# A change to a kernel

A Trainium2 kernel in raw Bass. Each change is traced through the code before it is run; then its result is given, and at the end why.

## The inputs

The reference program's inputs, by name, type and shape:

~~~text
L0_attn_x: float32 [8, 512, 128]
L0_attn_wq1: float32 [64, 64]
L0_attn_bq1: float32 [64]
L0_attn_wk1: float32 [64, 64]
L0_attn_bk1: float32 [64]
L0_attn_wv1: float32 [64, 64]
L0_attn_bv1: float32 [64]
L0_attn_wo1: float32 [64, 64]
L0_attn_bo1: float32 [64]
L0_attn_wq2: float32 [64, 64]
L0_attn_bq2: float32 [64]
L0_attn_wk2: float32 [64, 64]
L0_attn_bk2: float32 [64]
L0_attn_wv2: float32 [64, 64]
L0_attn_bv2: float32 [64]
L0_attn_wo2: float32 [64, 64]
L0_attn_bo2: float32 [64]
L0_attn_g1: float32 [64]
L0_attn_be1: float32 [64]
L0_attn_g2: float32 [64]
L0_attn_be2: float32 [64]
L0_attn_w_ff1: float32 [512, 128]
L0_attn_b_ff1: float32 [512]
L0_attn_w_ff2: float32 [128, 512]
L0_attn_b_ff2: float32 [128]
L0_attn_g_ff: float32 [128]
L0_attn_be_ff: float32 [128]
L0_ffn_Wg: float32 [128, 16]
L0_ffn_w1: float32 [16, 128, 512]
L0_ffn_w2: float32 [16, 512, 128]
L1_attn_Wq: float32 [128, 128]
L1_attn_Wk: float32 [128, 128]
L1_attn_Wv: float32 [128, 128]
L1_attn_Wo: float32 [128, 128]
L1_ffn_gate_w: float32 [8, 128]
L1_ffn_gate_b: float32 [8]
L1_ffn_w0: float32 [8, 256, 128]
L1_ffn_b0: float32 [8, 256]
L1_ffn_w1: float32 [8, 256, 128]
L1_ffn_b1: float32 [8, 256]
L1_ffn_w2: float32 [8, 128, 256]
L1_ffn_b2: float32 [8, 128]
~~~

## The kernel

This version passes the check below. Parts that the changes do not touch are left out, as marked.

~~~python
import math
from contextlib import ExitStack
import numpy as np
import concourse.bass as bass
from concourse import mybir
F32, BF16 = mybir.dt.float32, mybir.dt.bfloat16
U32, I32 = mybir.dt.uint32, mybir.dt.int32
ALU = mybir.AluOpType
ACT = mybir.ActivationFunctionType
AX = mybir.AxisListType
P = 128
NB, S, D = 8, 512, 128
QT = S // P
NT = NB * QT
# ... lines 15 to 17 left out
STRIP = 64
PARTS = 6
ROW_ALIBI = PARTS * HD
ROW_SHIFT = ROW_ALIBI + 3
ROW_END = ROW_SHIFT + 2
VW = 32
SCALE = 1.0 / math.sqrt(HD)
EPS = 1e-5
MASK = -1.0e30
BIG = 3.0e38
E0, F0 = 16, 512
CAP = NB * S // E0
FC0 = F0 // P
E1, F1, TOP = 8, 256, 2
FC1 = F1 // P
SLOTS1 = 2 * P
CT1 = SLOTS1 // P
TILES1 = NB * S * TOP // SLOTS1 + E1
FILLS = NB * S // SLOTS1
PACK1 = 2 * F1 + FC1 * D + 2 * FC1 + D
C_IDENT = 0
C_HOLT = C_IDENT + P
N_HOLT = QT * (QT + 1) // 2
C_BEFORE = C_HOLT + N_HOLT * P
C_MASK_QK = C_BEFORE + P
C_MASK_KQ = C_MASK_QK + P
C_EXP0 = C_MASK_KQ + P
C_EXP1 = C_EXP0 + E0
C_FILL = C_EXP1 + E1
C_DUMP = C_FILL + FILLS
C_TILE = C_DUMP + NT
C_END = C_TILE + TILES1
def holt_block(st, tt):
    return st * QT - st * (st - 1) // 2 + tt - st
def constants():
    c = np.zeros((P, C_END), np.float32)
    n = np.arange(P)
    c[:, C_IDENT:C_IDENT + P] = np.eye(P)
    c[:, C_BEFORE:C_BEFORE + P] = n[:, None] < n[None, :]
    row, col = n[:, None] % STRIP, n[None, :STRIP]
    c[:, C_MASK_QK:C_MASK_QK + P] = np.where(n[None, :] > n[:, None], MASK, 0)
    c[:, C_MASK_KQ:C_MASK_KQ + STRIP] = MASK
    c[:, C_MASK_KQ + STRIP:C_MASK_KQ + P] = np.where(col < row, MASK, 0)
    c[:, C_EXP0:C_EXP0 + E0] = np.arange(E0) - E0
    c[:, C_EXP1:C_EXP1 + E1] = np.arange(E1) - E1
    c[:, C_FILL:C_FILL + FILLS] = SLOTS1 * np.arange(FILLS)
    c[:, C_DUMP:C_DUMP + NT] = E0 * CAP + P * np.arange(NT)[None, :] + n[:, None]
    c[:, C_TILE:C_TILE + TILES1] = np.arange(TILES1)
    alpha, beta = 0.1, 0.1
    level, trend = np.zeros(S), np.zeros(S)
    level[0] = 1.0
    rows = [level]
    for t in range(1, S):
        x = np.zeros(S)
        x[t] = 1.0
        new = alpha * x + (1 - alpha) * (level + trend)
        trend = beta * (new - level) + (1 - beta) * trend
        level = new
        rows.append(level)
    holt = np.stack(rows, 1)
    for st in range(QT):
        for tt in range(st, QT):
            at = C_HOLT + holt_block(st, tt) * P
            c[:, at:at + P] = holt[st * P:(st + 1) * P, tt * P:(tt + 1) * P]
    return c
def alibi():
    base = 2.0 ** (-8.0 / H)
    slopes = np.array([np.float32(base ** i) for i in range(1, H + 1)], np.float32)
    order = [2 * g + j for j in range(2) for g in range(NG)]
    return (slopes[order][:, None] * (np.arange(S) - S // 2)[None, :].astype(np.float32)).astype(np.float32)
class Tally:
    def __init__(self, adds):
        self.adds, self.n = adds, {}
    def at(self, name):
        return self.n.get(name, 0)
    def step(self, step):
        for name, k in self.adds(step).items():
            self.n[name] = self.n.get(name, 0) + k
def wait(eng, sem, value):
    if value > 0:
# ... lines 98 to 104 stand in the diff
PLACES = 32
FROM_CHIP = 3
BANKS, RING, MAX_BANK, SUM_BANK, MISC_BANK = 8, 3, 3, 6, 7
MISC = {
    0: {0: [("zTa", 2)], 1: [("ln3a", -2), ("zT", 2)], 2: [("shift", 0, 1)], 3: [("ln3b", -2), ("norm", -1, QT - 1)], 4: [("q", 2)],
        5: [("onT", -1)], 6: [("k", 2)], 7: [("proj", -1)], 8: [("pmom", -1, 0), ("v", 1), ("load", 3)], 9: [("pmom", -1, 1), ("x2T", -2)],
        10: [("ln1", -1), ("z", 1)], 11: [("logits", -2)], 12: [("gather", -1), ("norm", 0, 0)], 16: [("yT", -1), ("fetch", 2, 0)],
        17: [("ff1", -1, 0)], 18: [("ff1", -1, 1)], 19: [("norm", 0, 1)], 20: [("ff1", -1, 2)], 21: [("ff1", -1, 3)],
        22: [("shift", 1, 0)], 23: [("gate", -1), ("ff2a", -1)], 24: [("ff2", -1)], 25: [("tanh", -1), ("fmom", -1, 0)], 26: [("fmom", -1, 1)],
        27: [("ln2", -1), ("norm", 0, 2), ("gz", -1)], 29: [("mix", -1)], 31: [("store", -1)]},
    1: {0: [("zT", 2)], 2: [("shift", 0, 1)], 4: [("norm", -1, QT - 1)], 6: [("q", 2)], 8: [("k", 2)], 9: [("onT", -1)],
        11: [("v", 1)], 13: [("norm", 0, 0)], 15: [("proj", -1)], 18: [("fetch", 2, 0)], 19: [("shift", 1, 0)], 21: [("norm", 0, 1)],
        29: [("norm", 0, 2)]},
# ... lines 118 to 124 stand in the diff
}
def mixed(d, load, *at):
    places = {}
    for place, name in zip((load, *at), ("loadx", "gather", "gate", "tanh", "gz", "mix", "store")):
        if place is not None:
            places.setdefault(place, []).append((name, d))
    return places
def merged(*tables):
    places = {}
    for table in tables:
        for place, steps in table.items():
            places.setdefault(place, []).extend(steps)
    return places
def sends(lo, *places):
    table = {}
    for t, place in enumerate(places, lo):
        table.setdefault(place, []).append(("send", 0, t))
    return table
def routed(g, choose, count, ends, slots, weigh, table):
    return merged(*({place: [("choose", 0, (g, part))]} for part, place in enumerate(choose)), {count: [("count", 0, g), ("place", 0, (g, 0))]},
                  {ends: [("place", 0, (g, 1))]}, {slots: [("place", 0, (g, 2))]}, {weigh: [("weigh", 0, g)]}, {table: [("place", 0, (g, 3))]})
EXTRA = {
    -2: {5: [("rstd0", 0, 2)], 7: [("rstd0", 0, 3)], **{8 + i: [("gates", 0, i)] for i in range(NB + 1)}},
    -1: {0: [("choose0", 0, 0)], 2: [("choose0", 0, 1)], 4: [("count0", 0)], 5: [("scan0", 0), ("wide", 0)], 9: [("fold", 0)], 14: [("slots0", 0)], 17: [("weigh0", 0)],
         18: [("send0", 0, 0)], 24: [("send0", 0, 1)]},
    0: {8: [("send0", 0, 2)], 16: [("send0", 0, 3)], 26: [("positions", 0)]},
    2: {24: [("masks", 0)]},
    NB - 3: routed(0, (13, 15, 18, 21), 25, 29, 30, 28, 31),
# ... lines 153 to 161 stand in the diff
    if layer == 0:
        (quad, kt), c = divmod(i // 4, QT), i % 4
        return c % 2, (), [(2 * quad + c // 2, kt, 0, S, 0)]
    quad, e = divmod(i, 10)
    slot, j = 2 * quad + e % 4 // 2, e % 2
    if e < 4:
        return j, (0,), [(slot, 0, 0, S, 0)]
    if e < 8:
        return j, (0, 3), [(slot, 1, P, S, 0), (slot, 3, 3 * P, S, 3 * P)]
    return j, (0, 2), [(2 * quad + k, 2, 2 * P, S, 2 * P * k) for k in range(2)]
def max_unit(i, layer):
    half, r = divmod(i, UNITS[layer] // 2)
    if layer == 0:
        slot, r = divmod(r, 2 * QT)
        return half, 1 - r % 2, [(QT * half + slot, r // 2, 0, S, 0)]
    quad, e = divmod(r, 10)
    j, first = 1 - e % 2, QT * half + 2 * quad
    slot = first + e % 4 // 2
    if e < 4:
        return half, j, [(slot, 3, 0, S, 0)]
    if e < 8:
        return half, j, [(slot, 2, 0, 3 * P, 0), (slot, 0, 0, P, 3 * P)]
    return half, j, [(first + k, 1, 0, 2 * P, 2 * P * k) for k in range(2)]
def sums_of(layer):
    if layer == 0:
        return {4 * g + 3: g for g in range(H)}
    return {10 * u + last: 3 * u + k for u in range(QUADS) for k, last in enumerate((3, 7, 9))}
def ends_quad(group, layer):
    return (group + 1) % (QT if layer == 0 else 3) == 0
def plan(b):
    def live(d):
        return 0 <= b + d < STREAM
    def layer(d):
        return min(b + d, STREAM - 1) // NB
    steps = []
    def add(name, d, arg=0):
        steps.append((name, d, arg, layer(d)))
    def misc(place):
        for k in range(2):
            for step in ({NB: LAST0, ROUTE1: NEXT1}.get(b, MISC[0]) if k == 0 else MISC[1]).get(place, []):
                if not live(step[1]) or layer(step[1]) != k or step[0] == "load" and b + step[1] < FROM_CHIP:
                    continue
                if step[0] == "fetch":
                    fetch(*step[1:])
                else:
                    add(*step)
        for step in EXTRA.get(b, {}).get(place, []):
            add(*step)
    def fetch(d, half):
        add("fetch", d, (half, NB <= b + d < NB + 2))
    def total(d, group, late):
        add("sum", d, (group, late))
        if not late and ends_quad(group, layer(d)):
            add("take", d, group // (QT if layer(d) == 0 else 3))
    scores = UNITS[layer(0)] if live(0) else 0
    maxima = UNITS[layer(1)] if live(1) else 0
    units = max(scores, maxima)
    late = {}
    if live(-1):
        last = UNITS[layer(-1)]
        late = {at + RING - last: (-1, g) for at, g in sums_of(layer(-1)).items() if at + RING >= last}
    if live(0):
        late.update({at + RING: (0, g) for at, g in sums_of(layer(0)).items()})
    if live(1):
        fetch(1, 1)
    if b == -1:
        add("rest", 0)
    if live(-1) and layer(-1) == 0:
        add("loadx", -1)
    if b == STREAM:
        for at in sorted(late):
            add("sum", late[at][0], (late[at][1], RING - 1 - at))
        for name in ("tail_take", "tail_norm", "tail_turn", "tail_out"):
            for half in range(2):
                add(name, -1, half)
        return steps
    place = 0
    for u in range(units):
        si = u if u < scores else None
        mi = u * maxima // units if maxima and (u + 1) * maxima // units > u * maxima // units else None
        if maxima == units:
            mi = u
        steps.append(("unit", 0, (si, mi, layer(1)), layer(0)))
        if scores and u - 1 in late and ends_quad(late[u - 1][1], layer(late[u - 1][0])):
            d, g = late[u - 1]
            add("take", d, g // (QT if layer(d) == 0 else 3))
        if mi is not None and (mi + 1) % (maxima // 2) == 0:
# ... lines 249 to 255 stand in the diff
        misc(place)
        place += 1
    return steps
WORK = 18 * S
def adds(step):
    name, d, arg, layer = step
    both = {"misc": 1, "misc_free": 1}
    if name == "unit":
        return {**({"scores": 1, "probs": 1} if arg[0] is not None else {}), **({"max_in": 1, "max_out": 1} if arg[1] is not None else {})}
    if name == "fetch":
        return {f"strips{arg[0]}": 16 * (4 + 4 * arg[1])}
    table = {
        "load": {"z_in": 16}, "loadx": {"x_in": 16}, "sum": {"summed": 1}, "take": {"taken": 1},
        "norm": {**both, "dve": 1}, "zTa": {}, "zT": both,
        "q": {**both, "split": 1, "pool": 3, "q_out": 16 * PARTS}, "k": {**both, "split": 1, "pool": 3, "k_out": 16 * PARTS},
        "v": both, "z": both, "shift": {**both, "shift_in": 64}, "minus": {"dve": 1, "minus": 1},
        "onT": both, "yT": both, "ff1": both, "x2T": both, "logits": both,
        "proj": both, "pmom": {"dve": 1, **({"moments": 1, "rstd": 1, "pool": 1} if arg == 1 else {})},
        "fmom": {"dve": 1, **({"moments": 1, "rstd": 1, "pool": 1} if arg == 1 else {})},
        "ln1": {"pool": 3, "y": 1, "yb": 1}, "ff2a": {},
        "ff2": both,
        "ln2": {"pool": 2, "s": 1}, "gather": {"rows": 16 * QT * (1 if layer == 0 else TOP)},
        "gate": {"gate_in": 1, "pool": 0 if layer == 0 else 1}, "tanh": {"gate_tanh": 1}, "gz": {"gate_out": 1},
        "mix": {"pool": 1, "x2": 1}, "store": {"x2_out": 16}, "tail_take": {"tail_taken": 1},
        "tail_norm": {"tail_norm_in": 1, "tail_norm": 1, "dve": 1}, "tail_turn": {"tail_turn_in": 1, "tail_turn": 1},
        "tail_out": {"tail_out_in": 1, "tail_free": 1, "x2": 1, "x2_out": 16},
        "ln3a": {"dve": 1, "moments": 1, "rstd": 1, "pool": 1}, "ln3b": {"xn2": 1},
        "gates": {}, "rstd0": {}, "choose0": {}, "count0": {}, "scan0": {}, "slots0": {}, "weigh0": {}, "send0": {}, "wide": {}, "fold": both,
        "positions": {}, "masks": {}, "rest": {}, "choose": {}, "count": both, "place": {}, "weigh": {}, "send": {},
    }
    return table[name]
def batches():
    for b in range(-2, STREAM + 1):
        yield b, plan(b)
def columns(buf):
    at = [0]
    def take(n):
        at[0] += n
        return buf[:, at[0] - n:at[0]]
    return take
def attention(nc, const, psum, banks, strips, tokens, xn2, work, dram, weights, routes, out, setup_of, experts_of):
    with ExitStack() as ctx:
        def sb(name, shape, dt=F32):
            return ctx.enter_context(nc.sbuf_tensor(f"a_{name}", shape, dt))
        sems = {k: ctx.enter_context(nc.semaphore(f"a_{k}")) for k in (
            "z_in", "x_in", "scores", "probs", "summed", "taken", "misc", "misc_free", "split",
            "q_out", "k_out", "strips0", "strips1", "max_in", "max_out", "minus", "shift_in", "moments", "rstd",
            "y", "yb", "s", "rows", "gate_in", "gate_tanh", "gate_out",
            "x2", "x2_out", "xn2", "dve", "pool", "tail_taken", "tail_norm_in", "tail_norm", "tail_turn_in", "tail_turn", "tail_out_in", "tail_free")}
        ps_sum, ps_misc = banks[:, SUM_BANK, :], banks[:, MISC_BANK, :]
        q_strip, k_strip, v_aug = strips["q"], strips["k"], strips["v"]
        probs = [sb(f"probs{i}", [P, 4, S]) for i in range(2)]
        probs_c = sb("probs_c", [P, 4, S // 2])
        z_in, z_T = sb("z_in", [P, QT, D]), [sb(f"z_T{i}", [P, S]) for i in range(2)]
        whole = {k: sb(f"{k}_whole", [P, S]) for k in "qk"}
        parts = {k: sb(f"{k}_parts", [P, 3, S], BF16) for k in "qk"}
        rest = sb("rest", [P, S])
        neg_max = sb("neg_max", [P, 2, QT, NG])
        masked = sb("masked", [P, 2, S], BF16)
        minus = sb("minus", [P, QT, 2 * NG], BF16)
        shift = sb("shift", [2 * NG, S], BF16)
        o_strip = [sb(f"o_strip{i}", [P, S]) for i in range(2)]
        o_norm = [sb(f"o_norm{i}", [P, QT, D]) for i in range(2)]
        o_den = sb("o_den", [P, QT, 4])
        o_T = sb("o_T", [P, S])
        resid = [sb(f"resid{i}", [P, QT, D]) for i in range(3)]
        z, e_out, gz, sg, *others = (tokens[:, QT * i:QT * (i + 1), :] for i in range(NB))
        gathered = (others[:1], others[:TOP])
        y0, y1, y2 = others[1:]
        z_both = others[TOP:]
        take = columns(work)
        x_in, x2, s0_out, y3, y, yb, t0, t1, t2 = (take(S).rearrange("p (t d) -> p t d", t=QT) for _ in range(9))
        y_T, xn2_T, hid = take(S), take(S), take(FC0 * S).rearrange("p (c n) -> p c n", c=FC0)
        s1_out = resid
        norms = {k: (sb(f"{k}_stats", [P, n, 6]), sb(f"{k}_moments", [P, n, 2]), sb(f"{k}_veps", [P, n]), sb(f"{k}_rstd", [P, n]))
                 for k, n in (("pmom", 2 * QT), ("fmom", QT), ("ln3a", QT))}
        w_of = weights["by_layer"]
        w_ff1, w_ff2, b_ff1, bo, g12, be12, b_ff2, g_ff, be_ff, wg, bg = (weights[k] for k in (
            "w_ff1", "w_ff2", "b_ff1", "bo", "g12", "be12", "b_ff2", "g_ff", "be_ff", "gate_w1", "gate_b1"))
        bqk = {"q": weights["bqs"], "k": weights["bk"]}
        ident, ident_bf = const["ident"], const["ident_bf"]
        def by_batch(ap):
            return ap.rearrange("(b t p) d -> b p t d", b=NB, p=P)
        z_src = by_batch(dram["xn"])
        x_src = (by_batch(dram["x"]), by_batch(dram["x2"]))
        x_dst = (by_batch(dram["x2"]), by_batch(out))
# ... lines 342 to 344 left out
        routed = ((experts0_sems["placed"], 1, experts0_sems["weighed"], 3),
                  (experts1_sems["slots"], len(GROUPS1), experts1_sems["weighed"], 3 * len(GROUPS1)))
        with nc.Block() as block:
            @block.sync
            def _(sp):
                n = Tally(adds)
                setup["load_sync"](sp)
                for b, steps in batches():
# ... lines 353 to 356 left out
                    if b == MIX1:
                        experts1["tiles_sync"](sp)
                    for step in steps:
                        name, d, arg, layer = step
                        at = b + d - NB * layer
# ... lines 362 to 369 left out
                        if name == "loadx":
                            wait(sp, sems["x2"], n.at("x2"))
# ... lines 372 to 381 left out
                        if name == "fetch":
# ... lines 383 to 386 left out
                            wait(sp, sems["scores"], n.at("scores"))
# ... lines 388 to 409 left out
                        if name == "tail_out":
                            wait(sp, sems["x2"], n.at("x2") + 1)
                            sp.dma_start(x_dst[layer][at][:, 2 * arg:2 * arg + 2, :], x2[:, 2 * arg:2 * arg + 2, :]).then_inc(sems["x2_out"], 16)
                        if name == "store":
                            wait(sp, sems["x2"], n.at("x2"))
                            sp.dma_start(x_dst[layer][at], x2[:]).then_inc(sems["x2_out"], 16)
# ... lines 416 to 418 left out
            def _(pe):
# ... lines 420 to 437 left out
                for b, steps in batches():
# ... lines 439 to 442 left out
                    if b == NB - 1:
                        setup["masks_ready"](pe)
                    if b == 1 or b == MIX1:
# ... lines 446 to 449 left out
                    for step in steps:
# ... lines 451 to 453 left out
                        if name == "unit":
                            si, mi, max_layer = arg
                            q_now, k_now, q_next, k_next = q_strip[par], k_strip[par], q_strip[1 - par], k_strip[1 - par]
                            sbank, mbank = banks[:, n.at("scores") % RING, :], banks[:, MAX_BANK + n.at("max_in") % RING, :]
                            js, masked_s, score_pieces = score_unit(si, layer) if si is not None else (0, (), [])
                            half, jm, max_pieces = max_unit(mi, max_layer) if mi is not None else (0, 1, [])
                            def score_piece(i):
# ... lines 461 to 463 left out
                                if i == len(score_pieces) - 1 and not masked_s:
                                    mm.then_inc(sems["scores"], 1)
# ... lines 466 to 471 left out
                            if si is not None:
                                if si % (UNITS[layer] // 2) == 0:
                                    wait(pe, sems["shift_in"], n.at("shift_in"))
                                wait(pe, sems["probs"], n.at("probs") - (RING - 1))
                            if mi is not None:
                                if mi % (UNITS[max_layer] // 2) == 0:
# ... lines 478 to 486 left out
                            for i in range(2):
                                if masked_s:
                                    mm = mask_piece(sbank, masked_s, js, 1 - i, i == 1)
                                    mm.then_inc(sems["scores"], 1) if i == 1 else None
# ... lines 491 to 534 left out
                        if name == "zT" and layer == 1:
                            wait(pe, sems["xn2"], b + d - NB + 1)
                            claim()
                            for t in range(QT):
                                mm = pe.transpose(ps_misc[:, t * P:(t + 1) * P], xn2[:, QT * (b + d - NB) + t, :], ident[:])
# ... lines 540 to 612 left out
                            claim()
                            for t in range(QT):
                                mm = pe.transpose(ps_misc[:, t * P:(t + 1) * P], xn2[:, QT * (b + d) + t, :], ident[:])
                            mm.then_inc(sems["misc"], 1)
                        if name == "logits":
                            claim()
                            for t in range(QT):
                                mm = pe.matmul(ps_misc[:, t * E1:(t + 1) * E1], xn2_T[:, t * P:(t + 1) * P], wg[:], start=True, stop=True)
                            mm.then_inc(sems["misc"], 1)
                        n.step(step)
            @block.scalar
            def _(act):
                n = Tally(adds)
                setup["load_scalar"](act)
                for b, steps in batches():
                    if b == 0:
                        wait(act, experts0_sems["placed"], 1)
                        wait(act, experts0_sems["weighed"], 3)
                        setup["weights_ready"](act)
                    if b == 1:
                        experts0["tiles_scalar"](act)
                    if b == MIX1:
                        experts1["tiles_scalar"](act)
                    for step in steps:
                        name, d, arg, layer = step
                        at = b + d - NB * layer
                        causal, par = layer == 1, (b + d) % 2
                        if name == "unit" and arg[0] is not None:
                            si = arg[0]
                            bank = banks[:, n.at("scores") % RING, :]
                            e = si % 10
                            if si % 4 == 0 if layer == 0 else e in (0, 4, 8):
                                wait(act, sems["summed"], n.at("summed"))
                            wait(act, sems["scores"], n.at("scores") + 1)
                            if layer == 0:
                                act.activation(probs[si // 4 % 2][:, si % 4, :], bank, ACT.Exp).then_inc(sems["probs"], 1)
                            elif e < 8:
                                act.activation(probs[e // 4][:, e % 4, :], bank, ACT.Exp).then_inc(sems["probs"], 1)
                            else:
                                act.activation(probs_c[:, e - 8:4:2, :], bank.rearrange("p (k n) -> p k n", k=2), ACT.Exp).then_inc(sems["probs"], 1)
                        if name == "take":
                            wait(act, sems["summed"], n.at("summed"))
                            act.activation(o_strip[arg % 2][:], ps_sum, ACT.Copy).then_inc(sems["taken"], 1)
                        if name == "tail_take":
                            wait(act, sems["summed"], n.at("summed"))
                            part = slice(2 * P * arg, 2 * P * (arg + 1))
                            act.activation(o_strip[(QT - 1) % 2][:, part], ps_sum[:, part], ACT.Copy).then_inc(sems["tail_taken"], 1)
                        if name == "tail_turn":
                            wait(act, sems["tail_turn_in"], n.at("tail_turn_in") + 1)
                            part = slice(2 * P * arg, 2 * P * (arg + 1))
                            act.activation(o_T[:, part], banks[:, 2 + arg, part], ACT.Copy).then_inc(sems["tail_turn"], 1)
                        if name in ("zT", "onT", "yT", "x2T"):
                            wait(act, sems["misc"], n.at("misc") + 1)
                            dst = {"zT": z_T[par], "onT": o_T, "yT": y_T, "x2T": xn2_T}[name]
                            act.activation(dst[:], ps_misc, ACT.Copy).then_inc(sems["misc_free"], 1)
                        if name == "shift":
                            wait(act, sems["misc"], n.at("misc") + 1)
                            wait(act, sems["shift_in"], n.at("shift_in"))
                            act.activation(shift[:], ps_misc[0:2 * NG, :], ACT.Copy).then_inc(sems["misc_free"], 1)
                        if name == "gates":
                            setup["gates_scalar"](act, arg)
                        if name == "count0":
                            experts0["route_scalar"](act)
                            experts0["count_scalar"](act)
                        if name == "v":
                            if b + d <= 1:
                                setup["values_ready"](act)
                            wait(act, sems["misc"], n.at("misc") + 1)
                            wait(act, sems["summed"], n.at("summed"))
                            act.activation(v_aug[par][:, :, :, 0:HD], ps_misc.rearrange("p (t h v) -> p t h v", t=QT, h=H),
                                           ACT.Copy).then_inc(sems["misc_free"], 1)
                        if name in ("q", "k"):
                            if b + d == 0:
                                setup["bias_ready"](act)
                            wait(act, sems["misc"], n.at("misc") + 1)
                            wait(act, sems["split"], n.at("split") - 1)
                            act.activation(whole[name][:], ps_misc, ACT.Identity, bias=0.0 if causal else bqk[name][:, 0:1],
                                           scale=SCALE if name == "q" else 1.0).then_inc(sems["misc_free"], 1)
                        if name == "ff1":
                            wait(act, sems["misc"], n.at("misc") + 1)
# ... lines 693 to 699 stand in the diff
                            experts1["count_scalar"](act, arg).then_inc(sems["misc_free"], 1)
                            experts1["route_scalar"](act, arg)
                        if name == "tanh":
                            wait(act, sems["gate_in"], n.at("gate_in"))
                            act.activation(e_out[:], z[:], ACT.Tanh).then_inc(sems["gate_tanh"], 1)
                        n.step(step)
            @block.vector
            def _(dve):
                n = Tally(adds)
                linked = [0]
                def link(op):
                    linked[0] += 1
                    op.then_inc(sems["dve"], 1)
                    wait(dve, sems["dve"], n.at("dve") + linked[0])
                def moments_of(name, src, width, lo, hi):
                    v = src[:].rearrange("p t d -> p (t d)")
                    stats, moments, _, _ = norms[name]
                    for i in range(lo, hi):
                        op = dve.bn_stats(stats[:, i, :], v[:, i * width:(i + 1) * width])
                    link(op)
                    for i in range(lo, hi):
                        op = dve.bn_aggr(moments[:, i, :], stats[:, i, :])
                    return op
                for b, steps in batches():
                    if b == -2:
                        setup["vector"](dve)
                    if b == 0:
                        setup["weights_ready"](dve)
                    if b == NB - 1:
                        setup["masks_ready"](dve)
                    if b == 1:
                        experts0["tiles_vector"](dve)
                    if b == MIX1:
                        experts1["tiles_vector"](dve)
                    for step in steps:
                        name, d, arg, layer = step
                        at = b + d - NB * layer
                        par = (b + d) % 2
                        linked[0] = 0
                        if name == "unit" and arg[1] is not None:
                            _, mi, max_layer = arg
                            bank = banks[:, MAX_BANK + n.at("max_in") % RING, :]
                            half, j, pieces = max_unit(mi, max_layer)
                            slot, qt, *_ = pieces[0]
                            hd, e = QT * j + slot % QT, mi % 10
                            wait(dve, sems["max_in"], n.at("max_in") + 1)
                            if max_layer == 0:
                                dve.tensor_reduce(neg_max[:, half, qt, hd:hd + 1], bank, AX.X, ALU.max, negate=True).then_inc(sems["max_out"], 1)
                            else:
                                wait(dve, sems["max_out"], n.at("max_out") - 1)
                                for i, (_, qt, lo, hi, at) in enumerate(pieces):
                                    best = neg_max[:, half, qt, hd + (i if e >= 8 else 0):hd + (i if e >= 8 else 0) + 1]
                                    op = dve.tensor_tensor_reduce(masked[:, n.at("max_in") % 2, at:at + hi - lo], bank[:, at:at + hi - lo],
                                                                  const["mask_wide"][:, S - (hi - lo):S], -1.0, BIG, ALU.add, ALU.min, best)
                                op.then_inc(sems["max_out"], 1)
                        if name == "choose0":
                            if arg == 0:
                                setup["logits_ready"](dve)
                            experts0["choose_vector"](dve, arg)
                        if name == "slots0":
                            experts0["slots_vector"](dve)
                        if name == "weigh0":
                            experts0["weigh_vector"](dve)
                        if name == "wide":
                            setup["wide_vector"](dve)
                        if name == "fold":
                            wait(dve, sems["misc"], n.at("misc") + 1)
                            dve.tensor_tensor(bo[:], ps_misc[:, 0:D], bo[:], ALU.add).then_inc(sems["misc_free"], 1)
                        if name == "masks":
                            setup["masks_vector"](dve)
                        if name == "minus":
                            wait(dve, sems["max_out"], n.at("max_out"))
                            wait(dve, sems["shift_in"], n.at("shift_in"))
                            best = neg_max[:, arg, :, :]
                            link(dve.tensor_copy(minus[:, :, 0:NG], best))
                            dve.tensor_tensor(minus[:, :, NG:2 * NG], best, minus[:, :, 0:NG], ALU.subtract).then_inc(sems["minus"], 1)
                        if name == "norm":
                            wait(dve, sems["misc"], n.at("misc") + 1)
                            v = ps_misc.rearrange("p (t c v) -> p t c v", t=QT, c=4)
                            link(dve.reciprocal(o_den[:], v[:, :, :, HD]))
# ... lines 780 to 810 left out
                        if name == "place" and arg[1] == 1:
                            experts1["tile_vector"](dve, arg[0])
                        if name == "place" and arg[1] == 3:
# ... lines 814 to 816 left out
                        if name == "gz":
                            wait(dve, sems["gate_tanh"], n.at("gate_tanh"))
                            dve.scalar_tensor_tensor(gz[:], e_out[:], 1.0, z[:], ALU.add, ALU.mult).then_inc(sems["gate_out"], 1)
# ... lines 820 to 828 left out
                        if name == "tail_out":
# ... lines 830 to 832 left out
                            if arg == 0:
                                wait(dve, sems["x2"], n.at("x2"))
                            dve.tensor_tensor(sg[:, tiles, :], banks[:, 4 + arg, :].rearrange("p (t d) -> p t d", t=QT)[:, tiles, :], gz[:, tiles, :],
# ... lines 836 to 840 left out
                            dve.tensor_tensor(x2[:, tiles, :], sg[:, tiles, :], x_in[:, tiles, :], ALU.add).then_inc(sems["x2"], 1)
                        if name == "ln3a":
                            wait(dve, sems["x2"], n.at("x2"))
                            moments_of("ln3a", x2, D, 0, QT).then_inc(sems["moments"], 1)
# ... lines 845 to 851 left out
            def _(pool):
# ... lines 853 to 866 left out
                for b, steps in batches():
# ... lines 868 to 871 left out
                    if b == MIX1:
                        experts1["done_pool"](pool)
                    for step in steps:
                        name, d, arg, layer = step
                        at = b + d - NB * layer
# ... lines 877 to 901 left out
                        if name == "ln2":
# ... lines 903 to 909 left out
                        if name == "ln3b":
                            _, moments, _, rstd = norms["ln3a"]
                            wait(pool, sems["rstd"], n.at("rstd"))
                            for t in range(QT):
                                op = pool.tensor_scalar(xn2[:, QT * at + t, :], x2[:, t, :], moments[:, t, 0:1], rstd[:, t:t + 1], ALU.subtract, ALU.mult)
                            op.then_inc(sems["xn2"], 1)
                        if name == "gather":
                            wait(pool, *routed[layer][0:2])
# ... lines 918 to 923 left out
                        if name == "gate":
                            wait(pool, sems["rows"], n.at("rows"))
                            wait(pool, *routed[layer][2:4])
# ... lines 927 to 944 left out
                        if name == "place" and arg[1] == 0:
                            wait(pool, sems["misc_free"], n.at("misc_free"))
                            experts1["scan_pool"](pool, arg[0])
                        if name == "place" and arg[1] == 2:
# ... lines 949 to 956 left out
                        if name == "mix":
                            wait(pool, sems["gate_out"], n.at("gate_out"))
                            wait(pool, sems["x2"], n.at("x2"))
# ... lines 960 to 965 left out
                            link(pool.tensor_tensor(sg[:], gz[:], (s0_out if layer == 0 else s1_out[at % 3])[:], ALU.mult))
                            pool.tensor_tensor(x2[:], sg[:], x_in[:], ALU.add).then_inc(sems["x2"], 1)
# ... lines 968 to 983 left out
def running_sums(pool, link, totals, before, run, pos):
    src, k, i = totals, 1, 0
    while k < NT:
# ... lines 987 to 1017 left out
def normalise0(nc, ctx, const, banks, strips, dram, w, tokens, work, logits, weights, loads):
# ... lines 1019 to 1023 left out
    sems = {k: ctx.enter_context(nc.semaphore(f"n0_{k}")) for k in names}
# ... lines 1025 to 1104 left out
    def gates_tensor(pe, s):
        if s < NB:
# ... lines 1107 to 1120 left out
    def gates_scalar(act, s):
        if s == NB:
            act.wait_ge(sems["scored"], NB)
# ... lines 1124 to 1180 left out
        dve.tensor_copy(const["before"][:], const["all"][:, C_BEFORE:C_BEFORE + P]).then_inc(sems["casts"], 1)
# ... lines 1182 to 1217 left out
    sems = {k: ctx.enter_context(nc.semaphore(f"m0_{k}")) for k in names}
# ... lines 1219 to 1367 left out
        dve.tensor_copy(route["at"][0][:], slot[:]).then_inc(sems["placed"], 1)
# ... lines 1369 to 1403 left out
def experts1(nc, ctx, xn_all, work, const, psum, dram, w, route):
# ... lines 1405 to 1409 left out
    sems = {k: ctx.enter_context(nc.semaphore(f"m1_{k}")) for k in names}
    ps_scores, ps_max, ps_sum, ps_misc = psum
    logits, weight, at = route["logits"], route["weight"], route["at"]
# ... lines 1413 to 1576 left out
    def scan_pool(pool, g):
        link = linking_pool(pool)
        n = GROUPS1[g][1] - GROUPS1[g][0]
        before, totals = (counts[:, i * width(g):(i + 1) * width(g)].rearrange(by_expert, e=E1) for i in range(2))
        src, k, i, at_g = totals, 1, 0, tiled(pos, g)
        while k < n:
# ... lines 1583 to 1594 left out
    def tile_vector(dve, g):
# ... lines 1596 to 1605 left out
        while k < E1:
# ... lines 1607 to 1688 left out
def build(nc, w, out):
    with ExitStack() as ctx:
# ... lines 1691 to 1698 left out
        dram = {
            "x": w["x"], "xn": scratch("xn", [NB * S, D]), "x2": scratch("x2", [NB * S, D]),
            **{k: [scratch(f"{k}_rows{i}", [2 * HD, PARTS, NG, S], BF16) for i in range(2)] for k in "qk"},
            "alibi": scratch("alibi_rows", [H, ROW_SHIFT - ROW_ALIBI, S], BF16),
            "sent0": scratch("sent0", [E0 * CAP + NB * S, D]), "made0": scratch("made0", [E0 * CAP, D]),
# ... lines 1704 to 1713 left out
        routes = [{"at": [sb(f"at{n}{i}", [P, NT], U32) for i in range(k)], "weight": [sb(f"weight{n}{i}", [P, NT]) for i in range(k)]}
                  for n, k in ((0, 1), (1, TOP))]
# ... lines 1716 to 1734 left out
def layout(v):
# ... lines 1736 to 1748 left out
    return {
        "x": f["L0_attn_x"].reshape(NB * S, D), "zeros": np.zeros((P, 1024), np.float32), "consts": constants(), "alibi": alibi(),
# ... lines 1751 to 1761 left out
def kernel(**inputs):
# ... lines 1763 to 1767 left out
    out = nc.dram_tensor("out", (NB * S, D), F32, kind="ExternalOutput").ap()
    build(nc, aps, out)
    r = run_bass_kernel_spmd(nc, [{f"in_{k}": a for k, a in arrays.items()}], core_ids=[0])
    return r.results[0]["out"].reshape(NB, S, D)
~~~

## The check

Each version is built for the chip and then run in the instruction-level simulator with its race detector on. The run must end, and the outputs must be finite and agree with the reference within bounds. A version can fail by a data race, a semaphore race, a deadlock, NaN or inf, wrong values, a read of memory that it has not written, or a refusal by the build. The simulator fills memory that was never written with NaN and refuses most reads of bytes that still belong to an earlier tile.

## Change 1, to the kernel above

~~~diff
--- before.py
+++ after.py
@@ -98,7 +98,7 @@
         eng.wait_ge(sem, value)
 STREAM = 2 * NB
 ROUTE1 = NB + 1
-MIX1 = NB + 2
+MIX1 = NB + 3
 GROUPS1 = ((0, 16), (16, 24), (24, NT))
 QUADS = H // 4
 UNITS = (H * QT, 10 * QUADS)
@@ -118,7 +118,7 @@
 }
 LAST0 = {
     **MISC[0], 12: [("gather", -1)], 16: [("fetch", 2, 0)], 17: [("yT", -1)], 18: [("ff1", -1, 0)], 19: [("ff1", -1, 1)], 20: [("ff1", -1, 2)], 21: [("ff1", -1, 3)],
-    27: [("ln2", -1), ("gz", -1)], 30: [("mix", -1)],
+    27: [("ln2", -1), ("gz", -1)], 29: [], 30: [("mix", -1)],
 }
 NEXT1 = {
     **MISC[0], 1: [], 2: [("ln3a", -2)], 3: [("ln3b", -2)], 9: [], 11: [], 6: [("x2T", -2)], 7: [("logits", -2)],
@@ -153,9 +153,12 @@
     NB - 2: sends(0, *4 * (0,), *4 * (13,), *4 * (30,)),
     NB - 1: merged(routed(1, (12, 13, 15, 16), 18, 21, 22, 23, 25), sends(12, *4 * (17,), *4 * (30,))),
     NB: sends(20, *4 * (18,)),
-    ROUTE1: merged(routed(2, (8, 9, 10, 11), 14, 17, 18, 20, 22), sends(24, *8 * (19,))),
-    **{MIX1 + i: mixed(-2, 8, 0, 18, 22, 24, 26, 28) for i in range(4)},
-    MIX1 + 4: merged(mixed(-2, 8, 0, 9, 13, 14, 15, 17), mixed(-1, 18, 10, 20, 26, 27, 28, 30)),
+    ROUTE1: routed(2, (9, 11, 13, 15), 19, 22, 23, 24, 26),
+    ROUTE1 + 1: sends(24, *4 * (0,), *4 * (14,)),
+    MIX1: mixed(-3, 8, 0, 18, 22, 24, 26, 28),
+    MIX1 + 1: merged(mixed(-3, 8, 0, 16, 20, 22, 24, 26), mixed(-2, 27, 17)),
+    MIX1 + 2: merged(mixed(-3, None, None, 0, 4, 5, 7, 9), mixed(-2, 12, 10, 22, 26, 27, 29, 31)),
+    MIX1 + 3: merged(mixed(-2, 8, 0, 9, 13, 14, 15, 17), mixed(-1, 18, 10, 20, 26, 27, 28, 30)),
     STREAM - 1: merged(mixed(-1, 8, 0, 9, 13, 14, 18, 20), mixed(0, 21, 10, 20, 26, 27)),
 }
 def score_unit(i, layer):
@@ -249,7 +252,7 @@
             add("minus", 1, mi // (maxima // 2))
         if scores and u in late:
             total(*late[u], RING)
-        while place < PLACES and (place + 1) * units <= (u + 1) * PLACES:
+        while place < PLACES and (place + 1) * units <= (u + (2 if scores == maxima == UNITS[0] else 1)) * PLACES:
             misc(place)
             place += 1
     while place < PLACES:
@@ -693,7 +696,7 @@
                             act.activation(hid[:, arg, :], ps_misc, ACT.Relu, bias=b_ff1[:, arg:arg + 1]).then_inc(sems["misc_free"], 1)
                         if name == "proj" and layer == 1:
                             wait(act, sems["misc"], n.at("misc") + 1)
-                            wait(act, sems["x2"], NB + at - 2)
+                            wait(act, sems["x2"], NB + max(at - 2, min(at - 1, 0)))
                             act.activation(s1_out[at % 3][:].rearrange("p t d -> p (t d)"), ps_misc, ACT.Copy).then_inc(sems["misc_free"], 1)
                         if name == "count":
                             wait(act, sems["misc"], n.at("misc") + 1)
~~~

### Trace

1. The diff, hunk by hunk.
 - `MIX1` goes from `NB + 2` (10) to `NB + 3` (11). It moves the `experts1` tile blocks and the `EXTRA` keys built on it.
 - `LAST0` gains `29: []`, which touches the count of `mix` steps and so semaphore `x2`.
 - `EXTRA`: routing of group 2 is spread over later places, sends 24..31 move to batch 10, and the layer 1 mixes are re-timed. This touches `x_in`, `x2`, `z`, `gz`, `sg`, the gathered rows and `s1_out`.
 - The place loop: misc steps come one unit earlier when `scores == maxima == UNITS[0]`.
 - `proj` of layer 1: the ACT wait on `x2` becomes `NB + max(at - 2, min(at - 1, 0))`.

2. Sizes. `max_unit` for layer 0 has four slots per half and `2 * QT` units per slot, so `UNITS[0]` is 64 and `H` is 16; `QUADS` is 4 and `UNITS[1]` is 40. `STREAM` is 16.

3. `LAST0`. It begins with `**MISC[0]`, which holds `29: [("mix", -1)]`, and also adds `30: [("mix", -1)]`. Was batch 7 mixed twice at b = 8? By `misc`, yes: both have k = 0 and layer 0, so the old count of `x2` after layer 0 was 9. With `29: []` it is 8, one per batch. Printed waits such as `wait(sp, sems["x2"], n.at("x2"))` follow `plan` and change with it. `gz` at 27 still precedes `mix` at 30, and `store` at 31 follows it. The only printed fixed count on `x2` is the `proj` wait.

4. The `proj` wait. It guards `s1_out[at % 3]`, which is `resid`.
 - at = 0: max(-2, -1) gives 7. at = 1: 8. at = 2: 8. at = 3: 9. at = 6: 12.
 - For at = 3 the slot is 0, last read by the mix of at = 0, which brings `x2` to 8 + 1 = 9. This is exact, now that layer 0 counts 8. at = 4 waits for 10 and at = 5 for 11, equally exact.
 - For at = 0, slot 0 would be layer 0's batch 6 if layer 0 rotates by batch modulo 3 (its lines are left out): 7 completed mixes cover it. Slot 1 would be batch 7, and 8 covers it. Slot 2 would be batch 5, and 8 covers it.

5. Can any of those waits hang? `proj` of at runs at b = at + 9, place 15.
 - at = 0, b = 9, needs 7; at = 1, b = 10, needs 8: batch 7's mix is at b = 8, place 30.
 - at = 3, b = 12, needs 9: `MIX1: mixed(-3, 8, 0, 18, 22, 24, 26, 28)` mixes at = 0 at b = 11, place 26.
 - at = 4, b = 13, needs 10: at = 1 is mixed at b = 12, place 24.
 - at = 5, b = 14, needs 11: at = 2 is mixed at b = 13, place 7.
 - at = 6, b = 15, needs 12: at = 3 is mixed at b = 13, place 29.
 Every awaited mix stands earlier in the plan that all engines walk, so no circle arises here.

6. Are all eight layer 1 batches mixed once? b = 11 with d = -3: at 0. b = 12: -3 gives 1, and -2 starts 2. b = 13: -3 finishes 2, -2 gives 3. b = 14: 4 and 5. b = 15: 6, and d = 0 starts 7, finished by the tail. `layer` of 11 - 3 = 8 is 1, as needed. `mixed` skips `None`, so at = 2 has one `loadx` and one `gather` (b = 12, places 27 and 17). The keys 9, 10, 11, 12, 13, 14 and 15 are distinct.

7. Do overlapped mixes clobber buffers? At b = 12, `gate` of at = 1 is at 16 and `gather` of at = 2 at 17. When that gate waits `n.at("rows")`, the later gather is not counted. The reverse guard, gather after gate, is in lines left out; a gather one place after the preceding gate also occurs in the former table (9 then 10). `loadx` of at = 2 at 27 waits `n.at("x2")`, which includes the mix at 24, the reader of `x_in`. At b = 13: gate 0, tanh 4, gz 5, mix 7, store 9, then gather 10, loadx 12, gate 22, mix 29, store 31. Each `loadx` follows the previous mix, and each `gate` follows the previous `gz`. `tanh` and `gz` wait on `gate_in` and `gate_tanh` at plan counts.

8. Lifetime of `s1_out`. The mix of at = 2 (b = 13, place 7) reads slot 2, written at b = 11; the next writer is at = 5 at b = 14 behind the wait for 11. The mix of at = 5 is at b = 14, place 28, after its own `proj` at place 15. Three slots suffice, closed by the new wait expression.

9. Routing group 2 at b = 9. `NEXT1` puts `ln3a` at 2, `ln3b` at 3, `x2T` at 6 and `logits` at 7; the choices start at 9. Count and scan are at 19, ends at 22, slots at 23, weigh at 24, table at 26: the same internal order as before. `wait(pool, sems["misc_free"], n.at("misc_free"))` covers the count before `scan_pool`. Sends 24..31 are four at place 0 and four at place 14 of b = 10, after the slots, and before the tile blocks at b = 11. `ln3b` of batch 7 wrote the last `xn2` tiles at b = 9; no printed line overwrites `xn2` later. The bodies of send and of the tile blocks are left out.

10. The tile blocks at b = 11 rather than 10. Both batches follow a layer 1 batch of 40 units, so the late sums have the same shape (offsets 0 and 2). The bank turn `n.at("scores") % RING` differs by 40 mod 3, but the ring is tracked by counts. PE's waits at `if b == 1 or b == MIX1:` are left out. `done_pool` and the first gather (place 0) move together with the blocks.

11. The place loop. For b = 0..6, `(place + 1) * 64 <= (u + 2) * 32` puts place p after u = 2p instead of 2p + 1; b = 7 has maxima 40 and keeps the old rule. The last place, 31, comes after u = 62.
 - Norms: a group's sum comes at u = 4g + 6, takes at u = 19, 35, 51 and 3. The norms at places 12, 19, 27 and 3 now fall at u = 24, 38, 54 and 6, all later than their takes.
 - `("fetch", 2, 0)` at place 16 falls after u = 32. Half 0 strips are read by score units 0..31, and `wait(sp, sems["scores"], n.at("scores"))` asks for all through unit 32. Safe by one unit.
 - `shift` for half 0 at place 22 is u = 44, after `minus` at u = 31. `shift` for half 1 at place 2 is u = 4, before si = 32 waits on it.
 - `v` at place 8 is u = 16; the old batch's last sum at u = 2 is already counted in `n.at("summed")`.
 Relative order among misc steps is unchanged.

12. Weighing. No certain fault was found. The riskiest new access is the ACT write of `s1_out[at % 3]` against the delayed mixes; `wait(act, sems["x2"], NB + max(at - 2, min(at - 1, 0)))` closes it, given the single mix in `LAST0`. The second is the half 0 fetch one unit earlier, closed by the `scores` wait. Remaining doubt lies in the unseen gather, send and tile bodies, where a race would be the likeliest failure. The forecast is a pass.

Verdict before the run: it passes the check (chance of passing: 82 in 100).

### Result

The version passed the check. It also gave the right result on a Trainium2 chip.

## Why change 1 passed

A near version failed with a data race:

~~~text
RaceCondition: Single-core race (core 0)
WRITE(a_resid0) without proper synchronization with prior op READ(a_resid0) which is Pool instruction #548, but this WRITE is only synchronized with Pool instructions through #547.
Prior Instruction I-16650 :  PL TensorTensor wait:S[a_misc_free]>=224 out=[dt.float32@tokens_set+1536:[[4096, 128], [1, 512]]] in=[dt.float32@tokens_set+1024:[[4096, 128], [1, 512]], dt.float32@a_resid0_set:[[512, 128], [1, 512]]] op=AluOpType.mult  update:S[a_pool]++1
[cut]
~~~

From that version to this one:

~~~diff
--- before.py
+++ after.py
@@ -119,5 +119,5 @@
 LAST0 = {
     **MISC[0], 12: [("gather", -1)], 16: [("fetch", 2, 0)], 17: [("yT", -1)], 18: [("ff1", -1, 0)], 19: [("ff1", -1, 1)], 20: [("ff1", -1, 2)], 21: [("ff1", -1, 3)],
-    27: [("ln2", -1), ("gz", -1)], 30: [("mix", -1)],
+    27: [("ln2", -1), ("gz", -1)], 29: [], 30: [("mix", -1)],
 }
 NEXT1 = {
@@ -697,5 +697,5 @@
                         if name == "proj" and layer == 1:
                             wait(act, sems["misc"], n.at("misc") + 1)
-                            wait(act, sems["x2"], NB + at - 2)
+                            wait(act, sems["x2"], NB + max(at - 2, min(at - 1, 0)))
                             act.activation(s1_out[at % 3][:].rearrange("p t d -> p (t d)"), ps_misc, ACT.Copy).then_inc(sems["misc_free"], 1)
                         if name == "count":
~~~

The likeliest break was the reuse of `s1_out[at % 3]`, that is `resid`. With `MIX1` one batch later, the mix of at = 0 runs at b = 11, place 26, and `proj` of at = 3 rewrites slot 0 at b = 12, place 15. The ACT write waits for `x2` at 9 in both versions: `NB + at - 2` and the new `max` agree from at = 2 on.

In the near version `LAST0` inherited `29: [("mix", -1)]` and added place 30, so batch 7 was mixed twice and layer 0 alone brought `x2` to 9. The wait could pass before at = 0 was mixed. The message names that read: a Pool multiply of gz and `a_resid0` into sg, the layer 1 mix. The writer is not named; it is likely `proj` of at = 3. `29: []` makes 9 mean that mix is done. The rule, from the code: a wait for a fixed value such as `NB + at - 2` protects a slot only if each earlier batch increments once.

The passing kernel before the change also counted double. There the mix of at = 0 was at b = 10, and ACT's `tanh` of at = 1 (b = 11, place 22) waited on `gate_in`, likely raised by Pool after that mix, before `proj` of at = 3. Now that `tanh` is at b = 12, place 20, too late.

The trace in hindsight. Steps 3 and 4 decided it: the doubled mix, the old total of 9, and "This is exact, now that layer 0 counts 8". Those are the lines the near run ties to the race. Step 4 hedged the layer 0 rotation of `resid` with "if", as those lines are left out; the higher waits for at = 0 and 1 are not what the message tests. Step 7's gather guard, step 9's send bodies and step 10's tile blocks rest on left-out lines; step 7 leaned partly on the former table. The passing run settles those doubts for the simulator, and the correct chip run shows no harm there.

To carry over. When a change delays a reader of a rotating buffer, recount every increment behind the writer's fixed semaphore value, including steps inherited through a merged table, since a duplicate step can meet the wait one batch early.
